# A change to a kernel

A Trainium2 kernel in raw Bass. Each change is traced through the code before it is run; then its result is given, and at the end why.

## The inputs

From the reference program:

~~~python
kernel_name = 'mk_lm_tower_d1_tok_ids256_r4_776507'
~~~

The reference program's inputs, by name, type and shape:

~~~text
x: int32 [8, 2048]
L0_tok_ple_table: float32 [32000, 512]
L0_attn_Wq_comp: float32 [64, 64]
L0_attn_Wkv_comp: float32 [64, 64]
L0_attn_Wqc: float32 [64, 48]
L0_attn_Wqr: float32 [64, 16]
L0_attn_Wkc: float32 [64, 48]
L0_attn_Wkr: float32 [64, 16]
L0_attn_Wv: float32 [64, 64]
L0_ffn_route_id: int32 [64]
L0_ffn_Wi: float32 [128, 64]
L0_ffn_bi: float32 [128]
L0_ffn_Wr: float32 [2, 16, 128, 128]
L0_ffn_br: float32 [2, 16, 128]
L0_ffn_Ws: float32 [2, 1, 128, 128]
L0_ffn_bs: float32 [2, 1, 128]
L0_ffn_Wo: float32 [64, 128]
L0_ffn_bo: float32 [64]
~~~

## The kernel

This version passes the check below.

~~~python
from contextlib import ExitStack
import concourse.bass as bass
import numpy as np
from concourse import mybir
from concourse.alu_op_type import AluOpType as ALU
ACT = mybir.ActivationFunctionType
AX = mybir.AxisListType
F32 = mybir.dt.float32
F32R = mybir.dt.float32r
BF16 = mybir.dt.bfloat16
I32 = mybir.dt.int32
P = 128
D = 64
BATCH, SEQ = 8, 2048
VOCAB, HIDDEN = 32000, 512
SLICE = 3
ROPE = 16
HID, N_LAYERS, N_EXPERTS = 128, 2, 16
ROUTED = BATCH * SEQ // 64
EPS = 1e-5
TILES = SEQ // P
QB = 512
BLOCKS = SEQ // QB
TPB = QB // P
EW = N_LAYERS * HID + N_LAYERS
WOW = 96
NEG = -1e30
def attention_chunks():
    chunks = []
    for i in range(BLOCKS):
        for kt in range(0, TPB * i, 2):
            chunks.append((i, [(kt, 0, QB, 0, ""), (kt + 1, 0, QB, QB, "")]))
        k = TPB * i
        chunks.append((i, [(k, 0, 512, 0, "edge"), (k + 1, 128, 384, 512, "edge")]))
        chunks.append((i, [(k + 2, 256, 256, 0, "edge"), (k + 3, 256, 256, 256, "full+edge")]))
    return chunks
CHUNKS = attention_chunks()
NS = len(CHUNKS)
LAST = [max(n for n, ch in enumerate(CHUNKS) if ch[0] == i) for i in range(BLOCKS)]
PBUF = 3
LAG = 2
def max_pieces():
    return [(t, g) for t in range(TILES) for g in range(t // TPB + 1)]
PIECES = max_pieces()
NM = len(PIECES)
T_EVENTS = sorted(
    [(3 * c + 4, 0, "xT", c) for c in range(BLOCKS)]
    + [(3 * c + 5, 0, "proj", c) for c in range(BLOCKS)]
    + [(3 * c + 7, 1, "kT", c) for c in range(BLOCKS)]
    + [(3 * c + 8, 1, "qT", c) for c in range(BLOCKS)]
    + [(s, 1, "mT", c) for c, s in enumerate((12, 16, NS + 2, NS + 10))]
)
NT = len(T_EVENTS)
T_ORDER = [(k, c) for _, _, _, k, c in sorted((s % NS, pt, s >= NS, k, c) for s, pt, k, c in T_EVENTS)]
T_TAIL = [(k, c) for s, _, k, c in T_EVENTS if s >= NS]
MAX_AT = {10: 2, 11: 2, 12: 1, 13: 2, 14: 2, 15: 3}
MAX_AT.update({s: 2 for s in range(16, NS + 10)})
F_EVENTS = sorted(
    [(h // 2, h % 2, "attn", i) for i, h in enumerate((8, 16, 38, 4))]
    + [((h + 2 * j) // 2, h % 2, k, c) for c, h in enumerate((18, 21, 28, 31))
       for j, k in enumerate(("x2T", "in", "mlp0", "mlp1", "out"))])
NF = len(F_EVENTS)
NF0 = 3
F_ORD = {(k, c): n for n, (_, _, k, c) in enumerate(F_EVENTS)}
F_ORD0 = {("attn", i): i for i in range(3)}
def tower_kernel(nc, ids, table, consts, rope, small, wi, wo, wr, ws, brt, bst, bi, bo, route, out):
    table_rows = table.rearrange("v (s d) -> (v s) d", d=D)
    out_v = out.rearrange("b (t p) d -> b p t d", p=P)
    with ExitStack() as ctx:
        def sb(name, shape, dt=F32):
            return ctx.enter_context(nc.sbuf_tensor(name, shape, dt))
        def bank(name, n=1):
            return ctx.enter_context(nc.psum_tensor(name, [P, 512 * n], F32))
        def sem(name):
            return ctx.enter_context(nc.semaphore(name))
        ident = sb("ident", [P, P])[:, :]
        conb = sb("conb", [P, 4 * P], BF16)
        identb, full_edge, edge, edge_q = conb[:, 0:P], conb[:, P:3 * P], conb[:, 2 * P:3 * P], conb[:, 3 * P:4 * P]
        rope_sb = sb("rope_sb", [P, 2, TILES, 2, ROPE])
        wqk = sb("wqk", [P, P])
        wv = sb("wv", [P, P])
        wi_sb = sb("wi_sb", [P, HID])
        wi_h = sb("wi_h", [P, HID], F32R)
        wi_l = sb("wi_l", [P, HID], F32R)
        wo_sb = sb("wo_sb", [P, WOW])
        experts = sb("experts", [P, N_EXPERTS + 1, EW])
        bi_sb = sb("bi_sb", [P, 1])
        bo_sb = sb("bo_sb", [P, D])
        route_i = sb("route_i", [1, 64], I32)
        route_f = sb("route_f", [1, 3, 64])
        route_e = sb("route_e", [1, 64], I32)
        rows_all = sb("rows_all", [P, P + TILES], I32)
        rows_now = sb("rows_now", [P, TILES], I32)
        gate = sb("gate", [P, 1])
        lnc = sb("lnc", [P, 3])
        G = [sb(f"G{n}", [P, TILES, D]) for n in range(2)]
        xn = [sb(f"xn{n}", [P, TILES, D]) for n in range(2)]
        stat = [sb(f"stat{n}", [P, 6, TILES]) for n in range(2)]
        Xs = [sb(f"Xs{n}", [P, TILES, P], F32R) for n in range(2)]
        XT = sb("XT", [P, QB])
        QK = sb("QK", [P, TPB, P])
        rt = sb("rt", [P, 2, TPB, 2, ROPE])
        QKs = sb("QKs", [P, TPB, 4 * D], F32R)
        QT = sb("QT", [P, QB], F32R)
        K1 = [sb(f"K1{n}", [P, SEQ], F32R) for n in range(2)]
        K2 = [sb(f"K2{n}", [P, SEQ], F32R) for n in range(2)]
        Q1 = [sb(f"Q1{n}", [P, SEQ], F32R) for n in range(2)]
        Q2 = [sb(f"Q2{n}", [P, SEQ], F32R) for n in range(2)]
        pm = [sb(f"pm{n}", [P, TPB, BLOCKS]) for n in range(2)]
        nm = [sb(f"nm{n}", [P, TPB]) for n in range(2)]
        mrow = sb("mrow", [TPB, P], F32R)
        prob_h = [sb(f"prob_h{n}", [P, 1024], F32R) for n in range(PBUF)]
        prob_l = [sb(f"prob_l{n}", [P, 1024], F32R) for n in range(PBUF)]
        prob = [sb(f"prob{n}", [P, 1024]) for n in range(2)]
        con = prob[0][:, 0:3 * P]
        sm = prob[1][0:D, 0:448]
        smc = prob[1][0:D, QB:QB + P]
        ids_i = prob[0][:, 3 * P:4 * P].bitcast(I32)
        ids_f = prob[0][:, 4 * P:6 * P].rearrange("p (n t) -> p n t", n=2)
        YS = sb("YS", [P, QB])
        rec = sb("rec", [P, TPB])
        att = sb("att", [P, TPB, D])
        H1 = [sb(f"H1{n}", [P, TILES, D]) for n in range(2)]
        H1b = sb("H1b", [P, TILES, D])
        X2s = sb("X2s", [P, TILES, P], F32R)
        X2T = sb("X2T", [P, QB], F32R)
        hid = [sb(f"hid{n}", [P, QB]) for n in range(3)]
        wexp = [sb(f"wexp{n}", [P, 2, EW]) for n in range(2)]
        O = [sb(f"O{n}", [P, TPB, D]) for n in range(2)]
        S = [bank(f"S{n}", 2) for n in range(2)]
        Y = bank("Y")
        M = bank("M")
        T = bank("T")
        F = bank("F")
        ids_in = sem("ids_in")
        load = sem("load")
        load2 = sem("load2")
        ready = sem("ready")
        folded = sem("folded")
        rows_ready = sem("rows_ready")
        gathered = sem("gathered")
        hres_in = sem("hres_in")
        ln_sum = [sem(f"ln_sum{n}") for n in range(2)]
        ln_xc = [sem(f"ln_xc{n}") for n in range(2)]
        ln_var = [sem(f"ln_var{n}") for n in range(2)]
        ln_sq = [sem(f"ln_sq{n}") for n in range(2)]
        ln_x = [sem(f"ln_x{n}") for n in range(2)]
        ln_h = [sem(f"ln_h{n}") for n in range(2)]
        ln_l = [sem(f"ln_l{n}") for n in range(2)]
        ones_in = sem("ones_in")
        turned = sem("turned")
        roped = sem("roped")
        split = sem("split")
        dup = [sem(f"dup{n}") for n in range(2)]
        mrow_in = sem("mrow_in")
        nm_ready = sem("nm_ready")
        s_full = sem("s_full")
        ph_ready, p_ready = sem("ph_ready"), sem("p_ready")
        pl_dve, pl_pool = sem("pl_dve"), sem("pl_pool")
        p_used = sem("p_used")
        y_free = sem("y_free")
        m_full, m_free = sem("m_full"), sem("m_free")
        t_full, t_free = sem("t_full"), sem("t_free")
        f_full, f_free = sem("f_full"), sem("f_free")
        h1_done = sem("h1_done")
        h1b_ready = sem("h1b_ready")
        w_in = [sem(f"w_in{n}") for n in range(2)]
        out_dma = [sem(f"out_dma{n}") for n in range(2)]
        def due(n):
            return not isinstance(n, int) or n > 0
        def t_at(k, c, b):
            tail = (k, c) in T_TAIL
            if isinstance(b, int) and b == 0 and not tail:
                return [o for o in T_ORDER if o not in T_TAIL].index((k, c))
            n = T_ORDER.index((k, c))
            if isinstance(b, int) and b == BATCH - 1 and tail:
                n = T_TAIL.index((k, c))
            return NT * (b + tail) - len(T_TAIL) + n
        def f_at(k, c, it):
            if isinstance(it, int) and it == 0:
                return F_ORD0[k, c]
            n = F_ORD[k, c]
            if isinstance(it, int) and it == BATCH and k != "attn":
                n -= sum(1 for i in range(3) if F_ORD["attn", i] < n)
            return NF * it + (NF0 - NF) + n
        def piece_at(step, tail):
            s = step + NS * tail
            if s not in MAX_AT:
                return []
            first = sum(n for x, n in MAX_AT.items() if x < s)
            return list(range(first, first + MAX_AT[s]))
        def lagging(b, par, s, lag):
            return (b, par, s - lag) if s >= lag else (b - 1, 1 - par, s - lag + NS)
        def exists(b):
            return not isinstance(b, int) or 0 <= b < BATCH
        def cut(s):
            _, parts = CHUNKS[s]
            width = parts[-1][3] + parts[-1][2]
            return width, width * 11 // 16
        def iteration(step_of, b, par):
            for s in range(NS):
                step_of(b, par, s)
        def run(eng, prologue, step_of):
            prologue()
            for b in (-2, -1, 0):
                iteration(step_of, b, b % 2)
            with eng.Fori(0, 3) as j:
                iteration(step_of, j * 2 + 1, 1)
                iteration(step_of, j * 2 + 2, 0)
            for b in (7, 8):
                iteration(step_of, b, b % 2)
        def on(b):
            if not isinstance(b, int):
                return True, True, True, True
            return 0 <= b < BATCH, 0 < b <= BATCH, -1 <= b < BATCH - 1, b < BATCH - 2
        block = ctx.enter_context(nc.Block())
        @block.sync
        def _(sp):
            def prologue():
                sp.dma_start(ids_i, ids).then_inc(ids_in, 16)
                sp.dma_start(ident, consts[:, 0:P]).then_inc(load, 16)
                sp.dma_start(con, consts[:, P:4 * P]).then_inc(load, 16)
                sp.dma_start(sm, small).then_inc(load, 16)
                sp.dma_start(rope_sb[:, :, :, :, :], rope).then_inc(load, 16)
                sp.dma_start(wi_sb[:, :], wi).then_inc(load, 16)
                sp.dma_start(route_i[:, :], route).then_inc(load2, 16)
                sp.dma_start(bi_sb[:, :], bi).then_inc(load2, 16)
                sp.dma_start(bo_sb[:, :], bo).then_inc(load2, 16)
                sp.dma_start(experts[:, N_EXPERTS, 0:2 * HID], ws).then_inc(load2, 16)
                sp.dma_start(experts[:, N_EXPERTS, 2 * HID:EW], bst).then_inc(load2, 16)
                sp.dma_start(experts[:, 0:N_EXPERTS, 0:2 * HID], wr).then_inc(load2, 16)
                sp.dma_start(experts[:, 0:N_EXPERTS, 2 * HID:EW], brt).then_inc(load2, 16)
                sp.wait_ge(ready, 1)
                sp.dma_start(wo_sb[:, 0:D], wo).then_inc(load2, 16)
            def step(b, par, s):
                attends, before, prepares, _ = on(b)
                if s == 0 and isinstance(b, int) and b == 0:
                    sp.wait_ge(ready, 4)
                if s == 13 and prepares:
                    if isinstance(b, int):
                        sp.wait_ge(gathered, 256 * (b + 2))
                    if due(b):
                        sp.wait_ge(h1b_ready, b)
                    sp.dma_start(H1[1 - par][:, :, :], G[1 - par][:, :, :]).then_inc(hres_in, 16)
                for (ev, _, k, c) in T_EVENTS:
                    if ev == s and prepares:
                        nb = b + 1
                        cols = slice(QB * c, QB * c + QB)
                        if k == "kT":
                            sp.wait_ge(t_free, t_at("kT", c, nb) + 1)
                            sp.dma_start(K2[1 - par][0:D, cols].bitcast(F32),
                                         K1[1 - par][0:D, cols].bitcast(F32)).then_inc(dup[c % 2], 16)
                        if k == "qT":
                            sp.wait_ge(t_free, t_at("qT", c, nb) + 1)
                            for dst, src in ((Q1[1 - par][0:D, cols], QT[D:P, :]), (Q1[1 - par][D:P, cols], QT[D:P, :]),
                                             (Q2[1 - par][0:D, cols], QT[0:D, :])):
                                sp.dma_start(dst.bitcast(F32), src.bitcast(F32)).then_inc(dup[c % 2], 16)
                    tail = ev - NS == s and attends
                    if (ev == s and prepares or tail) and k == "mT":
                        nb, q = (b, par) if tail else (b + 1, 1 - par)
                        sp.wait_ge(t_free, t_at("mT", c, nb) + 1)
                        sp.dma_start(Q2[q][D:D + 1, QB * c:QB * c + QB].bitcast(F32),
                                     mrow[:, :].bitcast(F32)).then_inc(mrow_in, 16)
                for (ev, _, k, c) in F_EVENTS:
                    if k == "x2T" and s == ev - 2 and before:
                        if c >= 2:
                            sp.wait_ge(f_free, f_at("mlp1", c - 2, b) + 1)
                        for r in range(2):
                            e = sp.value_load(route_e[0:1, bass.ds(8 * (b - 1) + 2 * c + r, 1)],
                                              min_val=0, max_val=N_EXPERTS)
                            sp.dma_start(wexp[c % 2][:, r, :], experts[:, bass.ds(e, 1), :].rearrange(
                                "p a n -> p (a n)")).then_inc(w_in[c % 2], 16)
                    if k == "out" and s == ev and before:
                        sp.wait_ge(f_free, f_at("out", c, b) + 1)
                        sp.dma_start(out_v[bass.ds(b - 1, 1), :, TPB * c:TPB * c + TPB, :].rearrange(
                            "a p t d -> (a p) t d"), O[c % 2][:, :, :]).then_inc(out_dma[c % 2], 16)
            run(sp, prologue, step)
            for n in range(2):
                sp.wait_ge(out_dma[n], 16 * (2 * BATCH + 1))
        @block.gpsimd
        def _(pool):
            def prologue():
                nc.gpsimd.memset(gate[:, :], 0.0)
                for n, x in enumerate((1.0 / D, EPS, -0.5)):
                    nc.gpsimd.memset(lnc[:, n:n + 1], x)
                nc.gpsimd.drain()
            def centre(n, src):
                p, st = nc.gpsimd, stat[n]
                p.tensor_tensor(st[:, 1, :], st[:, 0, :], lnc[:, 0:1].broadcast_to([P, TILES]), ALU.mult)
                p.drain()
                p.tensor_tensor(xn[n][:, :, :], src, st[:, 1, :].unsqueeze(2).broadcast_to([P, TILES, D]),
                                ALU.subtract).then_inc(ln_xc[n], 1)
            def normalise(n):
                p, st = nc.gpsimd, stat[n]
                for row, op in ((2, ALU.mult), (3, ALU.add), (4, ALU.pow)):
                    p.tensor_tensor(st[:, row + 1, :], st[:, row, :],
                                    lnc[:, row - 2:row - 1].broadcast_to([P, TILES]), op)
                    p.drain()
                p.tensor_tensor(xn[n][:, :, :], xn[n][:, :, :],
                                st[:, 5, :].unsqueeze(2).broadcast_to([P, TILES, D]), ALU.mult).then_inc(ln_x[n], 1)
            def low_part(n, xs):
                nc.gpsimd.tensor_tensor(xs[:, :, D:P], xn[n][:, :, :], xs[:, :, 0:D].bitcast(F32),
                                        ALU.subtract).then_inc(ln_l[n], 1)
            def step(b, par, s):
                attends, before, prepares, looks = on(b)
                lb, _, ls = lagging(b, par, s, 1)
                if exists(lb):
                    width, w = cut(ls)
                    pool.wait_ge(p_ready, NS * lb + ls + 1)
                    nc.gpsimd.tensor_tensor(prob_l[ls % PBUF][:, w:width], prob[ls % 2][:, w:width],
                                            prob_h[ls % PBUF][:, w:width].bitcast(F32),
                                            ALU.subtract).then_inc(pl_pool, 1)
                if s == 2 and prepares:
                    pool.wait_ge(ln_h[0], b + 2)
                    low_part(0, Xs[1 - par])
                if s == 7 and before:
                    pool.wait_ge(ln_h[1], b)
                    low_part(1, X2s)
                if s == 17 and looks:
                    pool.wait_ge(ln_sum[0], b + 3)
                    centre(0, G[par][:, :, :])
                if s == 19 and looks:
                    pool.wait_ge(ln_var[0], b + 3)
                    normalise(0)
                for (ev, _, k, c) in T_EVENTS:
                    if k == "proj" and ev == s and prepares:
                        nb = b + 1
                        pool.wait_ge(t_free, t_at("proj", c, nb) + 1)
                        r = QK[:, :, :].rearrange("p t (a d) -> p t a d", a=2)[:, :, :, D - ROPE:D]
                        cos, sin = (rope_sb[:, n, TPB * c:TPB * c + TPB] for n in range(2))
                        for half in range(2):
                            nc.gpsimd.tensor_tensor(rt[:, 1, :, :, half::2], r[:, :, :, 1 - half::2],
                                                    sin[:, :, :, half::2], ALU.mult)
                        nc.gpsimd.tensor_tensor(rt[:, 0], r, cos, ALU.mult).then_inc(turned, 1)
                        pool.wait_ge(turned, 4 * nb + c + 1)
                        nc.gpsimd.tensor_tensor(r, rt[:, 0], rt[:, 1], ALU.add).then_inc(roped, 1)
                if s == 2 and before:
                    pool.wait_ge(ln_sum[1], b)
                    centre(1, H1[1 - par][:, :, :])
                if s == 5 and before:
                    pool.wait_ge(ln_var[1], b)
                    normalise(1)
                if s == 1 and looks:
                    pool.wait_ge(rows_ready, b + 3)
                    if due(16 * (b + 1)):
                        pool.wait_ge(hres_in, 16 * (b + 1))
                    nc.gpsimd.tensor_tensor(gate[:, :], gate[:, :], gate[:, :], ALU.mult)
                if 1 <= s <= TILES and looks:
                    nc.gpsimd.indirect_dma_start(
                        out=G[par][:, s - 1, :], out_offset=None, in_=table_rows,
                        in_offset=bass.IndirectOffsetOnAxis(ap=rows_now[:, s - 1:s], axis=0),
                    ).then_inc(gathered, 16)
                if s == 12 and before:
                    pool.wait_ge(h1_done, 4 * b)
                    if not isinstance(b, int) or b > 1:
                        pool.wait_ge(f_free, f_at("out", 3, b - 1) + 1)
                    nc.gpsimd.tensor_tensor(H1b[:, :, :], H1[1 - par][:, :, :],
                                            bo_sb[:, :].unsqueeze(1).broadcast_to([P, TILES, D]),
                                            ALU.add).then_inc(h1b_ready, 1)
            run(pool, prologue, step)
        @block.scalar
        def _(act):
            def prologue():
                pass
            def relu(dst, src, bias):
                return nc.scalar.activation(dst, src, ACT.Relu, bias=bias)
            def step(b, par, s):
                attends, before, prepares, looks = on(b)
                if attends:
                    n = NS * b + s
                    i, parts = CHUNKS[s]
                    width = parts[-1][3] + parts[-1][2]
                    act.wait_ge(s_full, n + 1)
                    same = [m for m in range(NS) if m % PBUF == s % PBUF]
                    used = NS * b + s - PBUF + 1 if s >= PBUF else NS * (b - 1) + same[-1] + 1
                    if due(used):
                        act.wait_ge(p_used, used)
                    nc.scalar.activation(prob_h[s % PBUF][:, 0:width], S[s % 2][:, 0:width],
                                         ACT.Exp).then_inc(ph_ready, 1)
                for point in range(2):
                    if point == 1 and attends:
                        if due(n - 1):
                            act.wait_ge(pl_dve, n - 1)
                            act.wait_ge(pl_pool, n - 1)
                        nc.scalar.activation(prob[s % 2][:, 0:width], S[s % 2][:, 0:width],
                                             ACT.Exp).then_inc(p_ready, 1)
                    lb, _, ls = lagging(b, par, s, LAG)
                    if point == 1 and exists(lb) and ls in LAST:
                        act.wait_ge(p_used, NS * lb + ls + 1)
                        nc.scalar.activation(YS[:, :], Y[:, :], ACT.Copy).then_inc(y_free, 1)
                    for (ev, pt, k, c) in T_EVENTS:
                        tail = ev - NS == s and attends
                        if pt != point or not (ev == s and prepares or tail):
                            continue
                        nb, q = (b, par) if tail else (b + 1, 1 - par)
                        act.wait_ge(t_full, t_at(k, c, nb) + 1)
                        cols = slice(QB * c, QB * c + QB)
                        if k == "xT":
                            ins = nc.scalar.activation(XT[:, :], T[:, :], ACT.Copy)
                        if k == "proj":
                            ins = nc.scalar.activation(QK[:, :, :].rearrange("p t n -> p (t n)"), T[:, :], ACT.Copy)
                        if k == "kT":
                            ins = nc.scalar.activation(K1[q][:, cols], T[:, :], ACT.Copy)
                        if k == "qT":
                            if due(64 * (2 * nb + (c + 1) // 2)):
                                act.wait_ge(dup[(c + 1) % 2], 64 * (2 * nb + (c + 1) // 2))
                            ins = nc.scalar.activation(QT[:, :], T[:, :], ACT.Copy)
                        if k == "mT":
                            if due(16 * (4 * nb + c)):
                                act.wait_ge(mrow_in, 16 * (4 * nb + c))
                            ins = nc.scalar.activation(mrow[:, :], T[0:TPB, 0:P], ACT.Copy, scale=-1.0)
                        ins.then_inc(t_free, 1)
                    for (ev, pt, k, c) in F_EVENTS:
                        if pt != point or ev != s or not before or k in ("attn", "out"):
                            continue
                        act.wait_ge(f_full, f_at(k, c, b) + 1)
                        if k == "x2T":
                            ins = nc.scalar.activation(X2T[:, :], F[:, :], ACT.Copy)
                        if k == "in":
                            ins = relu(hid[0][:, :], F[:, :], bi_sb[:, 0:1])
                        if k in ("mlp0", "mlp1"):
                            layer = int(k[3])
                            for r in range(2):
                                ins = relu(hid[layer + 1][:, ROUTED * r:ROUTED * r + ROUTED],
                                           F[:, ROUTED * r:ROUTED * r + ROUTED],
                                           wexp[c % 2][:, r, 2 * HID + layer:2 * HID + layer + 1])
                        ins.then_inc(f_free, 1)
                if s == 2 and prepares:
                    act.wait_ge(ln_x[0], b + 2)
                    if due(NS * b):
                        act.wait_ge(p_used, NS * b)
                    nc.scalar.activation(Xs[1 - par][:, :, 0:D], xn[0][:, :, :], ACT.Copy).then_inc(ln_h[0], 1)
                if s == 3 and before:
                    act.wait_ge(ln_xc[1], b)
                    nc.scalar.activation(xn[0][:, :, :], xn[1][:, :, :], ACT.Square).then_inc(ln_sq[1], 1)
                if s == 6 and before:
                    act.wait_ge(ln_x[1], b)
                    nc.scalar.activation(X2s[:, :, 0:D], xn[1][:, :, :], ACT.Copy).then_inc(ln_h[1], 1)
                if s == 18 and looks:
                    act.wait_ge(ln_xc[0], b + 3)
                    nc.scalar.activation(xn[1][:, :, :], xn[0][:, :, :], ACT.Square).then_inc(ln_sq[0], 1)
            run(act, prologue, step)
        @block.tensor
        def _(pe):
            def prologue():
                pe.wait_ge(load, 16 * 5)
                pe.wait_ge(ready, 2)
                nc.tensor.matmul(T[:, P:P + D], sm[:, 0:P], sm[:, 256:320], start=True, stop=True)
                nc.tensor.matmul(T[:, P + D:2 * P], sm[:, P:2 * P], sm[:, 320:384], start=True, stop=True)
                nc.tensor.matmul(T[:, 2 * P:2 * P + D], smc[:, :], sm[:, 384:448], start=True,
                                 stop=True).then_inc(folded, 1)
                pe.wait_ge(ready, 3)
            def scores(b, par, s):
                n = NS * b + s
                i, parts = CHUNKS[s]
                if due(n - 1):
                    pe.wait_ge(p_ready, n - 1)
                if s == 0:
                    for d in dup:
                        pe.wait_ge(d, 128 * (b + 1))
                    pe.wait_ge(mrow_in, 16 * (4 * b + 2))
                if s == LAST[1] + 1:
                    pe.wait_ge(mrow_in, 16 * (4 * b + 3))
                if s == LAST[2] + 1:
                    pe.wait_ge(mrow_in, 16 * (4 * b + 4))
                for kt, q0, w, col, mask in parts:
                    dst = S[s % 2][:, col:col + w]
                    qs = slice(QB * i + q0, QB * i + q0 + w)
                    ks = slice(P * kt, P * kt + P)
                    nc.tensor.matmul(dst, K1[par][:, ks], Q1[par][:, qs], start=True, stop=False)
                    ins = nc.tensor.matmul(dst, K2[par][:, ks], Q2[par][:, qs], start=False, stop=not mask)
                    if mask == "edge":
                        ins = nc.tensor.matmul(dst[:, 0:P], identb, edge, start=False, stop=True)
                    if mask == "full+edge":
                        ins = nc.tensor.matmul(dst, identb, full_edge, start=False, stop=True)
                ins.then_inc(s_full, 1)
            def values(b, par, s):
                i, parts = CHUNKS[s]
                first = s == 0 or CHUNKS[s - 1][0] != i
                pe.wait_ge(ph_ready, NS * b + s + 1)
                if s == 0:
                    pe.wait_ge(ones_in, b + 1)
                if first:
                    if due(4 * b + i):
                        pe.wait_ge(y_free, 4 * b + i)
                for low in range(2):
                    if low:
                        pe.wait_ge(pl_dve, NS * b + s + 1)
                        pe.wait_ge(pl_pool, NS * b + s + 1)
                    for n, (kt, q0, w, col, _) in enumerate(parts):
                        last = s in LAST and n == len(parts) - 1 and low == 1
                        ins = nc.tensor.matmul(Y[:, q0:q0 + w], Xs[par][:, kt, :],
                                               (prob_l if low else prob_h)[s % PBUF][:, col:col + w],
                                               start=first and n == 0 and low == 0, stop=last)
                ins.then_inc(p_used, 1)
            def turn(k, c, nb, q):
                at = t_at(k, c, nb)
                if due(at):
                    pe.wait_ge(t_free, at)
                for j in range(TPB):
                    t = TPB * c + j
                    dst = T[:, P * j:P * j + P]
                    if k == "xT":
                        if j == 0 and c == 0:
                            pe.wait_ge(ln_l[0], nb + 1)
                        ins = nc.tensor.transpose(dst, Xs[q][:, t, :].bitcast(F32), ident)
                    if k == "proj":
                        if j == 0:
                            pe.wait_ge(t_free, t_at("xT", c, nb) + 1)
                        ins = nc.tensor.matmul(dst, XT[:, P * j:P * j + P], wqk[:, :], start=True, stop=True)
                    if k == "kT":
                        if j == 0:
                            pe.wait_ge(split, 4 * nb + c + 1)
                        ins = nc.tensor.transpose(dst, QKs[:, j, 2 * D:4 * D].bitcast(F32), ident)
                    if k == "qT":
                        ins = nc.tensor.transpose(dst, QKs[:, j, 0:2 * D].bitcast(F32), ident)
                if k == "mT":
                    pe.wait_ge(nm_ready, 4 * nb + c + 1)
                    ins = nc.tensor.transpose(T[0:TPB, 0:P], nm[c % 2][:, :], ident)
                ins.then_inc(t_full, 1)
            def piece(n, nb, q):
                t, g = PIECES[n]
                c = t // TPB
                if t % TPB == 0 and g == 0:
                    pe.wait_ge(dup[c % 2], 64 * (2 * nb + c // 2 + 1))
                if due(NM * nb + n):
                    pe.wait_ge(m_free, NM * nb + n)
                w = min(QB, P * (t + 1) - QB * g)
                last = g == c
                nc_w = max(w, 2 * P)
                ins = nc.tensor.matmul(M[:, 0:nc_w], Q1[q][:, P * t:P * t + P],
                                       K1[q][:, QB * g:QB * g + nc_w], start=True, stop=not last)
                if last:
                    ins = nc.tensor.matmul(M[:, w - P:w], identb, edge_q, start=False, stop=True)
                ins.then_inc(m_full, 1)
            def mlp(k, c, b):
                if due(f_at(k, c, b)):
                    pe.wait_ge(f_free, f_at(k, c, b))
                if k == "attn":
                    pe.wait_ge(y_free, 4 * b + c + 1 if c < 3 else 4 * b)
                    for j in range(TPB):
                        ins = nc.tensor.matmul(F[:, P * j:P * j + P], YS[:, P * j:P * j + P], wv[:, :],
                                               start=True, stop=True)
                if k == "x2T":
                    if c == 0:
                        pe.wait_ge(ln_l[1], b)
                    for j in range(TPB):
                        ins = nc.tensor.transpose(F[:, P * j:P * j + P], X2s[:, TPB * c + j, :].bitcast(F32), ident)
                if k == "in":
                    pe.wait_ge(f_free, f_at("x2T", c, b) + 1)
                    nc.tensor.matmul(F[:, :], wi_h[:, :], X2T[:, :], start=True, stop=False)
                    ins = nc.tensor.matmul(F[:, :], wi_l[:, :], X2T[:, :], start=False, stop=True)
                if k in ("mlp0", "mlp1"):
                    layer = int(k[3])
                    pe.wait_ge(f_free, f_at("in" if layer == 0 else "mlp0", c, b) + 1)
                    if layer == 0:
                        pe.wait_ge(w_in[c % 2], 32 * (2 * (b - 1) + c // 2 + 1))
                    for r in range(2):
                        cols = slice(ROUTED * r, ROUTED * r + ROUTED)
                        ins = nc.tensor.matmul(F[:, cols], wexp[c % 2][:, r, HID * layer:HID * layer + HID],
                                               hid[layer][:, cols], start=True, stop=True)
                if k == "out":
                    pe.wait_ge(f_free, f_at("mlp1", c, b) + 1)
                    for j in range(TPB):
                        ins = nc.tensor.matmul(F[:, P * j:P * j + WOW], hid[2][:, P * j:P * j + P],
                                               wo_sb[:, :], start=True, stop=True)
                ins.then_inc(f_full, 1)
            def step(b, par, s):
                attends, before, prepares, _ = on(b)
                if s == 0 and isinstance(b, int) and b == 0:
                    pe.wait_ge(ready, 4)
                if attends:
                    scores(b, par, s)
                todo = [(n, b + 1, 1 - par) for n in piece_at(s, 0)] if prepares else []
                todo += [(n, b, par) for n in piece_at(s, 1)] if attends else []
                half = (len(todo) + 1) // 2
                for point in range(2):
                    if point == 1:
                        lb, lpar, ls = lagging(b, par, s, LAG)
                        if exists(lb):
                            values(lb, lpar, ls)
                    now = todo[half:] if point else todo[:half]
                    if now:
                        piece(*now.pop(0))
                    for (ev, pt, k, c) in T_EVENTS:
                        if pt == point and ev == s and prepares:
                            turn(k, c, b + 1, 1 - par)
                        if pt == point and ev - NS == s and attends:
                            turn(k, c, b, par)
                    if now:
                        piece(*now.pop(0))
                    for (ev, pt, k, c) in F_EVENTS:
                        if pt == point and ev == s and (attends if k == "attn" and c < 3 else before):
                            mlp(k, c, b)
            run(pe, prologue, step)
        @block.vector
        def _(dve):
            def prologue():
                v = nc.vector
                dve.wait_ge(ids_in, 16)
                v.tensor_copy(ids_f[:, 0, :], ids_i[:, :])
                v.memset(rows_all[:, P:P + TILES].bitcast(F32), 0.0)
                v.drain()
                v.tensor_scalar(ids_f[:, 1, :], ids_f[:, 0, :], 0.0, float(VOCAB), ALU.is_lt, ALU.mult)
                v.drain()
                v.tensor_tensor(ids_f[:, 0, :], ids_f[:, 0, :], ids_f[:, 1, :], ALU.add)
                v.drain()
                v.tensor_scalar(ids_f[:, 0, :], ids_f[:, 0, :], 0.0, float(VOCAB - 1), ALU.max, ALU.min)
                v.drain()
                v.tensor_scalar(rows_all[:, 0:P], ids_f[:, 0, :], float(HIDDEN // D), float(SLICE), ALU.mult, ALU.add)
                v.drain()
                v.tensor_copy(rows_now[:, :], rows_all[:, 0:TILES]).then_inc(rows_ready, 1)
                v.memset(wo_sb[:, :], 0.0).then_inc(ready, 1)
                v.memset(wv[:, :], 0.0)
                dve.wait_ge(load, 16 * 5)
                v.tensor_scalar(smc[:, 0:D], sm[:, P:P + D], sm[:, P + D - 1:P + D], None, ALU.subtract)
                v.drain()
                v.tensor_copy(smc[:, D:P], smc[:, 0:D]).then_inc(ready, 1)
                v.tensor_copy(conb[:, 0:P], ident)
                v.tensor_copy(conb[:, P:4 * P], con)
                v.tensor_copy(wi_h[:, :], wi_sb[:, :])
                v.drain()
                v.tensor_tensor(wi_l[:, :], wi_sb[:, :], wi_h[:, :].bitcast(F32), ALU.subtract)
                dve.wait_ge(folded, 1)
                v.tensor_scalar(wqk[:, 0:D], T[:, P:P + D], D ** -0.5, None, ALU.mult)
                v.tensor_copy(wqk[:, D:P], T[:, P + D:2 * P])
                v.tensor_copy(wv[:, 0:D], T[:, 2 * P:2 * P + D])
                v.tensor_copy(wv[:, D:D + 1], ident[:, D - 1:D]).then_inc(ready, 1)
                for n in range(2):
                    v.memset(O[n][:, :, :], 0.0).then_inc(out_dma[n], 16)
                for q in (K2[0], Q2[0], K2[1], Q2[1]):
                    v.memset(q[D:P, :].bitcast(F32), 0.0)
                v.drain()
                for n in range(2):
                    v.memset(K2[n][D:D + 1, :].bitcast(F32), 1.0)
            def mlp_weights():
                v = nc.vector
                dve.wait_ge(load2, 16 * 8)
                for layer in range(N_LAYERS):
                    w = experts[:, N_EXPERTS, HID * layer:HID * layer + HID]
                    v.tensor_tensor(w, w, ident, ALU.add)
                v.drain()
                v.tensor_tensor(experts[:, 0:N_EXPERTS, :], experts[:, 0:N_EXPERTS, :],
                                experts[:, N_EXPERTS:N_EXPERTS + 1, :].broadcast_to([P, N_EXPERTS, EW]), ALU.add)
                v.tensor_copy(route_f[:, 0], route_i[:, :])
                v.drain()
                v.tensor_scalar(route_f[:, 1], route_f[:, 0], 0.0, None, ALU.is_ge)
                v.tensor_scalar(route_f[:, 2], route_f[:, 0], float(N_EXPERTS - 1), None, ALU.is_le)
                v.drain()
                v.tensor_tensor(route_f[:, 1], route_f[:, 1], route_f[:, 2], ALU.mult)
                v.tensor_scalar(route_f[:, 0], route_f[:, 0], -1.0, float(N_EXPERTS), ALU.max, ALU.min)
                v.drain()
                v.tensor_scalar(route_f[:, 0], route_f[:, 0], float(-N_EXPERTS), None, ALU.add)
                v.drain()
                v.tensor_tensor(route_f[:, 0], route_f[:, 0], route_f[:, 1], ALU.mult)
                v.drain()
                v.tensor_scalar(route_e[:, :], route_f[:, 0], float(N_EXPERTS), None, ALU.add).then_inc(ready, 1)
            def sums(n, which, src):
                nc.vector.tensor_reduce(stat[n][:, 2 * which, :], src, AX.X, ALU.add).then_inc(
                    (ln_sum if which == 0 else ln_var)[n], 1)
            def reduce_piece(n, nb):
                t, g = PIECES[n]
                c = t // TPB
                w = min(QB, P * (t + 1) - QB * g)
                dve.wait_ge(m_full, NM * nb + n + 1)
                nc.vector.tensor_reduce(pm[c % 2][:, t % TPB, g:g + 1], M[:, 0:w], AX.X, ALU.max).then_inc(m_free, 1)
                if t % TPB == TPB - 1 and g == c:
                    nc.vector.drain()
                    nc.vector.tensor_reduce(nm[c % 2][:, :], pm[c % 2][:, :, 0:c + 1], AX.X, ALU.max).then_inc(nm_ready, 1)
                    nc.vector.drain()
            def step(b, par, s):
                v = nc.vector
                attends, before, prepares, looks = on(b)
                if s == 1 and isinstance(b, int) and b == -1:
                    mlp_weights()
                if s == 0 and looks and not (isinstance(b, int) and b == -2):
                    if due(256 * (b + 2)):
                        dve.wait_ge(gathered, 256 * (b + 2))
                    v.tensor_copy(rows_now[:, :], rows_all[:, bass.ds(TILES * (b + 2), TILES)]).then_inc(rows_ready, 1)
                if s == 17 and looks:
                    dve.wait_ge(gathered, 256 * (b + 3))
                    sums(0, 0, G[par][:, :, :])
                if s == 19 and looks:
                    dve.wait_ge(ln_sq[0], b + 3)
                    sums(0, 1, xn[1][:, :, :])
                todo = [(n, b + 1) for n in piece_at(s, 0)] if prepares else []
                todo += [(n, b) for n in piece_at(s, 1)] if attends else []
                half = (len(todo) + 1) // 2
                for point in range(2):
                    for one in (todo[half:] if point else todo[:half]):
                        reduce_piece(*one)
                    lb, _, ls = lagging(b, par, s, 1)
                    if point == 0 and exists(lb):
                        _, w = cut(ls)
                        dve.wait_ge(p_ready, NS * lb + ls + 1)
                        v.tensor_tensor(prob_l[ls % PBUF][:, 0:w], prob[ls % 2][:, 0:w],
                                        prob_h[ls % PBUF][:, 0:w].bitcast(F32),
                                        ALU.subtract).then_inc(pl_dve, 1)
                    for (ev, pt, k, c) in T_EVENTS:
                        if point == 0 or not prepares:
                            continue
                        if k == "proj" and ev + 1 == s:
                            dve.wait_ge(roped, 4 * (b + 1) + c + 1)
                            if c > 0:
                                dve.wait_ge(t_full, t_at("qT", c - 1, b + 1) + 1)
                            v.tensor_copy(QKs[:, :, D:3 * D], QK[:, :, :])
                            v.drain()
                            low = QKs[:, :, :].rearrange("p t (f d) -> p t f d", f=4)[:, :, 0:4:3, :]
                            high = QKs[:, :, D:3 * D].rearrange("p t (a d) -> p t a d", a=2)
                            v.tensor_tensor(low, QK[:, :, :].rearrange("p t (a d) -> p t a d", a=2),
                                            high.bitcast(F32), ALU.subtract).then_inc(split, 1)
                        if k == "qT" and c == 3 and ev == s:
                            dve.wait_ge(t_full, t_at("xT", 3, b + 1) + 1)
                            v.memset(Xs[1 - par][:, :, D - 1:D].bitcast(F32), 1.0)
                            v.memset(Xs[1 - par][:, :, P - 1:P].bitcast(F32), 0.0).then_inc(ones_in, 1)
                    for (ev, pt, k, c) in F_EVENTS:
                        if pt != point or ev != s:
                            continue
                        if k == "attn" and (attends if c < 3 else before):
                            hb, q = (b, par) if c < 3 else (b - 1, 1 - par)
                            tiles = slice(TPB * c, TPB * c + TPB)
                            dve.wait_ge(f_full, f_at(k, c, b) + 1)
                            dve.wait_ge(hres_in, 16 * (hb + 1))
                            f = F[:, :].rearrange("p (t n) -> p t n", n=P)
                            v.reciprocal(rec[:, :].unsqueeze(2), f[:, :, D:D + 1])
                            v.drain()
                            v.tensor_tensor(att[:, :, :], f[:, :, 0:D], rec[:, :].unsqueeze(2).broadcast_to([P, TPB, D]),
                                            ALU.mult).then_inc(f_free, 1)
                            v.drain()
                            v.tensor_tensor(H1[q][:, tiles, :], att[:, :, :], H1[q][:, tiles, :],
                                            ALU.add).then_inc(h1_done, 1)
                        if k == "out" and before:
                            dve.wait_ge(f_full, f_at(k, c, b) + 1)
                            dve.wait_ge(h1b_ready, b)
                            dve.wait_ge(out_dma[c % 2], 16 * (2 * (b - 1) + c // 2 + 1))
                            f = F[:, :].rearrange("p (t n) -> p t n", n=P)
                            v.tensor_tensor(O[c % 2][:, :, :], f[:, :, 0:D], H1b[:, TPB * c:TPB * c + TPB, :],
                                            ALU.add).then_inc(f_free, 1)
                if s == 2 and before:
                    v.drain()
                    sums(1, 0, H1[1 - par][:, :, :])
                if s == 4 and before:
                    dve.wait_ge(ln_sq[1], b)
                    sums(1, 1, xn[0][:, :, :])
            run(dve, prologue, step)
_DTYPES = {"float32": F32, "int32": I32}
def shape_constants():
    k, q = np.arange(P)[:, None], np.arange(P)[None, :]
    edge = np.where(k > q, np.float32(NEG), np.float32(0))
    full = np.full((P, P), NEG, np.float32)
    consts = np.concatenate([np.eye(P, dtype=np.float32), full, edge, edge.T], axis=1)
    half = ROPE // 2
    theta = np.float32(1.0) / np.float32(10000.0) ** (np.arange(half, dtype=np.float32) / np.float32(half))
    angle = (np.arange(SEQ, dtype=np.float32)[:, None] * theta[None, :]).astype(np.float32)
    sin, cos = np.sin(angle), np.cos(angle)
    cos2 = np.repeat(cos, 2, axis=1)
    sin2 = np.stack([-sin, sin], axis=-1).reshape(SEQ, ROPE)
    tabs = np.stack([cos2, sin2]).reshape(2, TILES, P, 1, ROPE)
    tabs = np.broadcast_to(tabs, (2, TILES, P, 2, ROPE)).transpose(2, 0, 1, 3, 4)
    return np.ascontiguousarray(consts, np.float32), np.ascontiguousarray(tabs, np.float32)
def kernel(**inputs):
    import concourse.bacc as _bacc
    from concourse.bass_utils import run_bass_kernel_spmd as _run
    a = {k: np.asarray(v) for k, v in inputs.items()}
    at, ff = "L0_attn_", "L0_ffn_"
    consts, rope = shape_constants()
    wq, wkv = a[at + "Wq_comp"].T, a[at + "Wkv_comp"].T
    small = np.concatenate([wq, wq, wkv, wkv, a[at + "Wqc"], a[at + "Wqr"], a[at + "Wkc"], a[at + "Wkr"],
                            a[at + "Wv"]], axis=1)
    wit = a[ff + "Wi"].T
    arrays = {
        "ids": a["x"].reshape(P, P).T,
        "table": a["L0_tok_ple_table"],
        "consts": consts,
        "rope": rope,
        "small": small,
        "wi": np.concatenate([wit, wit], axis=0),
        "wo": a[ff + "Wo"].T,
        "wr": a[ff + "Wr"].transpose(3, 1, 0, 2).reshape(P, N_EXPERTS, N_LAYERS * HID),
        "ws": a[ff + "Ws"][:, 0].transpose(2, 0, 1).reshape(P, N_LAYERS * HID),
        "brt": a[ff + "br"].transpose(2, 1, 0),
        "bst": a[ff + "bs"][:, 0].T,
        "bi": a[ff + "bi"].reshape(P, 1),
        "bo": np.broadcast_to(a[ff + "bo"], (P, D)),
        "route": a[ff + "route_id"].reshape(1, 64),
    }
    nc = _bacc.Bacc("TRN2", target_bir_lowering=False, num_devices=1)
    feeds, args = {}, []
    for name, v in arrays.items():
        v = np.ascontiguousarray(v)
        feeds[f"in_{name}"] = v
        args.append(nc.dram_tensor(f"in_{name}", v.shape, _DTYPES[v.dtype.name], kind="ExternalInput").ap())
    args.append(nc.dram_tensor("out_0", (BATCH, SEQ, D), F32, kind="ExternalOutput").ap())
    tower_kernel(nc, *args)
    r = _run(nc, [feeds], core_ids=[0])
    return r.results[0]["out_0"]
~~~

## The check

Each version is built for the chip and then run in the instruction-level simulator with its race detector on. The run must end, and the outputs must be finite and agree with the reference within bounds. A version can fail by a data race, a semaphore race, a deadlock, NaN or inf, wrong values, a read of memory that it has not written, or a refusal by the build. The simulator fills memory that was never written with NaN and refuses most reads of bytes that still belong to an earlier tile.

## Change 1, to the kernel above

~~~diff
--- before.py
+++ after.py
@@ -53,7 +53,7 @@
 NT = len(T_EVENTS)
 T_ORDER = [(k, c) for _, _, _, k, c in sorted((s % NS, pt, s >= NS, k, c) for s, pt, k, c in T_EVENTS)]
 T_TAIL = [(k, c) for s, _, k, c in T_EVENTS if s >= NS]
-MAX_AT = {10: 2, 11: 2, 12: 1, 13: 2, 14: 2, 15: 3}
+MAX_AT = {10: 2, 11: 2, 13: 2, 14: 3, 15: 3}
 MAX_AT.update({s: 2 for s in range(16, NS + 10)})
 F_EVENTS = sorted(
     [(h // 2, h % 2, "attn", i) for i, h in enumerate((8, 16, 38, 4))]
@@ -196,7 +196,7 @@
         def cut(s):
             _, parts = CHUNKS[s]
             width = parts[-1][3] + parts[-1][2]
-            return width, width * 11 // 16
+            return width, width * 5 // 8
         def iteration(step_of, b, par):
             for s in range(NS):
                 step_of(b, par, s)
@@ -298,9 +298,6 @@
                     p.drain()
                 p.tensor_tensor(xn[n][:, :, :], xn[n][:, :, :],
                                 st[:, 5, :].unsqueeze(2).broadcast_to([P, TILES, D]), ALU.mult).then_inc(ln_x[n], 1)
-            def low_part(n, xs):
-                nc.gpsimd.tensor_tensor(xs[:, :, D:P], xn[n][:, :, :], xs[:, :, 0:D].bitcast(F32),
-                                        ALU.subtract).then_inc(ln_l[n], 1)
             def step(b, par, s):
                 attends, before, prepares, looks = on(b)
                 lb, _, ls = lagging(b, par, s, 1)
@@ -310,12 +307,6 @@
                     nc.gpsimd.tensor_tensor(prob_l[ls % PBUF][:, w:width], prob[ls % 2][:, w:width],
                                             prob_h[ls % PBUF][:, w:width].bitcast(F32),
                                             ALU.subtract).then_inc(pl_pool, 1)
-                if s == 2 and prepares:
-                    pool.wait_ge(ln_h[0], b + 2)
-                    low_part(0, Xs[1 - par])
-                if s == 7 and before:
-                    pool.wait_ge(ln_h[1], b)
-                    low_part(1, X2s)
                 if s == 17 and looks:
                     pool.wait_ge(ln_sum[0], b + 3)
                     centre(0, G[par][:, :, :])
@@ -432,12 +423,15 @@
                     nc.scalar.activation(Xs[1 - par][:, :, 0:D], xn[0][:, :, :], ACT.Copy).then_inc(ln_h[0], 1)
                 if s == 3 and before:
                     act.wait_ge(ln_xc[1], b)
+                    act.wait_ge(ln_l[0], b + 2 if prepares else BATCH)
                     nc.scalar.activation(xn[0][:, :, :], xn[1][:, :, :], ACT.Square).then_inc(ln_sq[1], 1)
-                if s == 6 and before:
+                if s == 7 and before:
                     act.wait_ge(ln_x[1], b)
                     nc.scalar.activation(X2s[:, :, 0:D], xn[1][:, :, :], ACT.Copy).then_inc(ln_h[1], 1)
                 if s == 18 and looks:
                     act.wait_ge(ln_xc[0], b + 3)
+                    if due(b):
+                        act.wait_ge(ln_l[1], b)
                     nc.scalar.activation(xn[1][:, :, :], xn[0][:, :, :], ACT.Square).then_inc(ln_sq[0], 1)
             run(act, prologue, step)
         @block.tensor
@@ -658,6 +652,9 @@
             def sums(n, which, src):
                 nc.vector.tensor_reduce(stat[n][:, 2 * which, :], src, AX.X, ALU.add).then_inc(
                     (ln_sum if which == 0 else ln_var)[n], 1)
+            def low_part(n, xs):
+                nc.vector.tensor_tensor(xs[:, :, D:P], xn[n][:, :, :], xs[:, :, 0:D].bitcast(F32),
+                                        ALU.subtract).then_inc(ln_l[n], 1)
             def reduce_piece(n, nb):
                 t, g = PIECES[n]
                 c = t // TPB
@@ -677,6 +674,12 @@
                     if due(256 * (b + 2)):
                         dve.wait_ge(gathered, 256 * (b + 2))
                     v.tensor_copy(rows_now[:, :], rows_all[:, bass.ds(TILES * (b + 2), TILES)]).then_inc(rows_ready, 1)
+                if s == 3 and prepares:
+                    dve.wait_ge(ln_h[0], b + 2)
+                    low_part(0, Xs[1 - par])
+                if s == 8 and before:
+                    dve.wait_ge(ln_h[1], b)
+                    low_part(1, X2s)
                 if s == 17 and looks:
                     dve.wait_ge(gathered, 256 * (b + 3))
                     sums(0, 0, G[par][:, :, :])
~~~

### Trace

1. The hunks.
 - `MAX_AT`: step 12 loses its piece and step 14 gains one. Touches bank M, `m_full`, `m_free`, `pm`, `nm`, and the PE and DVE lists.
 - `cut`: the share goes from 11/16 to 5/8. Touches `prob_l` and `prob`, on Pool and DVE.
 - Pool: the `low_part` definition and both calls go, with their waits on `ln_h[0]` and `ln_h[1]`.
 - ACT: a wait on `ln_l[0]` at s=3; the `X2s` copy moves from s=6 to s=7; a wait on `ln_l[1]` at s=18.
 - DVE: `low_part` is defined there and called at s=3 and s=8 behind the `ln_h` waits. Touches `xn`, `Xs`, `X2s`, `ln_l`.

2. Does `MAX_AT` still cover every piece? The chunks per block are 2, 4, 6, 8, so NS = 20. NM = 4·(1+2+3+4) = 40. The new head is 2+2+2+3+3 = 12, and steps 16..29 give 28, for 40 in all. From step 16 on the first indices are unchanged. Steps now hold: 10: 0,1; 11: 2,3; 13: 4,5; 14: 6,7,8; 15: 9,10,11. `if s not in MAX_AT: return []` handles step 12.

3. Are the pieces issued between their producers and consumers? Piece 4 is (4,0), and its wait is `dup[1] >= 64*(2*nb+1)`. That is fed by kT and qT of c=1 at steps 10 and 11, before step 13. Piece 12 stays at 16. mT c=0 at step 12 needs pieces 0..3 (step 11); mT c=1 at step 16 needs up to 11 (step 15). Could the c=3 copies meet the wait on `dup[1]` early? Their turns on PE come at steps 16 and 17, after piece 4 in PE's program order, so no.

4. Does a list of three lose one on PE? At step 14 `half` = 2: point 0 has 6 and 7, one popped before the turns and one after; point 1 has 8. All are issued. DVE reduces 6 and 7 at point 0, before its `prob_l` work, and 8 at point 1. Piece 7 waits for `m_free` from 6, and piece 8 for 7. Between them PE does proj c=3 (waiting on ACT's xT copy from step 13), x2T c=2 and `values` of chunk 12, whose `pl_dve` came at DVE step 13. No wait points forward.

5. The split: widths 1024, 896 and 512 give 640, 560 and 320. Both engines call the same `cut`, so `[0:w]` and `[w:width]` still tile the buffer, and PE waits for both `pl_dve` and `pl_pool`. This closes.

6. Operands of the moved subtraction. `xs[:, :, D:P]` is F32R in SBUF, the inputs are fp32 `xn` and a bitcast of the high half, all starting at partition 0. DVE already writes an F32R difference in `wi_l` and in `QKs`. The Trainium skill's hang with two SBUF inputs in different quadrants does not arise, since every start quadrant is 0. Names `low_part`, `before` and `prepares` are all defined inside the vector block.

7. Counts of `ln_l[0]`. Calls run for prepares: b=-1..6, eight in all. After iteration b the value is b+2, which matches PE's `nb + 1` at xT c=0 (step 4). ACT's new wait is b+2 for prepares; at b=7 and b=8 prepares is false and the value is BATCH = 8, reached at b=6. In the loop `on` returns True, so b+2 is used for 1..6. Each is reachable.

8. Counts of `ln_l[1]`. Calls run for b=1..8, value b. PE's x2T wait at step 9 is `b`. ACT at s=18 waits for b when `due(b)`: nothing at -2, -1, 0; register values 1..6 in the loop. At b=7 and 8 looks is false. Every value was posted at s=8 of the same iteration.

9. Can DVE's s=3 wait stall a chain that ACT needs? DVE waits for ACT's s=2 `Xs` copy. That copy needs `ln_x[0]` (Pool, s=19 of b-1) and `p_used >= 20b`, which is `values` of chunk 19 at PE step 1, fed by DVE step 0. Earlier in ACT step 2, `prob` waits for `pl_dve >= 20b+1`, DVE step 1. The tail mT c=2 at step 2 needs pieces up to 23, reduced at DVE step 1; PE's piece 25 before it needs reduction 24, DVE step 2. All precede DVE step 3. ACT's s=3 Square waits for `ln_l[0]` at the start of DVE step 3, and for `ln_xc[1]`, fed by DVE's s=2 sum. No cycle.

10. The same for s=8. ACT step 7 needs PE's xT c=1, kT c=0 (split at DVE step 6), piece 35 (reduction 34 at DVE step 7 point 0), `p_used` of chunk 5 (DVE step 6) and `ln_x[1]`, from Pool s=5 after DVE step 4. All earlier than DVE step 8. PE's first x2T is step 9. No cycle.

11. What did Pool's removed waits order? Pool's `centre(0)` at s=17 overwrites `xn[0]`, which ACT copied at s=2 and DVE now reads at s=3. It waits for `ln_sum[0]`, incremented by a DVE reduction issued after `low_part(0)`, which itself waited for `ln_h[0]`. The skill calls the DVE queue strict FIFO, and several reduce-piece drains and semaphore waits lie between, so both reads are covered. Likewise `centre(1)` at s=2 of the next b overwrites `xn[1]` behind `ln_sum[1]`, posted after `low_part(1)`.

12. ACT's own overwrites. Square into `xn[0]` at s=3 was formerly ordered behind Pool's low part through `ln_xc[1]`; now `act.wait_ge(ln_l[0], b + 2 if prepares else BATCH)` does it. Square into `xn[1]` at s=18 races with DVE's s=8 read unless `ln_l[1]` is waited for, which it is. Both waits sit before the Square.

13. `Xs` and `X2s` overwrites. ACT's copy waits for `p_used >= 20b`, the last `values` on `Xs[1-par]`; DVE follows through `ln_h[0]`. For `X2s`, the last transposes of the previous batch were consumed by ACT at step 15 under `f_full`, before its next s=7 copy. The DVE memset of column P-1 comes at step 17, on the same engine with drains between, and `ones_in` follows it. The high halves reach PE through ACT to DVE to `ln_l`.

14. Other Pool work near the removed waits: `prob_l` waits for `p_ready`, H1b for `h1_done`, the gathers for `hres_in` and `rows_ready`, rope for `t_free`. None relied on `ln_h`.

15. Weighing: no fault was found. The riskiest new access is DVE's read of `xn[0]` at s=3 against ACT's Square into the same buffer; the added `ln_l[0]` wait closes it, with correct counts through b=8. The forecast is that the version passes; the remaining doubt is a missed transitive ordering around `xn`.

Verdict before the run: it passes the check (chance of passing: 91 in 100).

### Result

The version passed the check.

## Why change 1 passed

A near version failed with a data race:

~~~text
RaceCondition: Single-core race (core 0)
WRITE(xn0) without proper synchronization with prior op READ(xn0) which is DVE instruction #178, but this WRITE is only synchronized with DVE instructions through #177.
Prior Instruction I-6187 : DVE TensorTensor wait:S[ln_h0]>=R[DVE_tmp_6112] out=[dt.float32r@Xs0_set+64:[[2048, 128], [128, 16], [1, 64]]] in=[dt.float32@xn0_set:[[1024, 128], [1, 1024]], dt.float32@Xs0_set:[[2048, 128], [128, 16], [1, 64]]] op=AluOpType.subtract  update:S[ln_l0]++1
[cut]
~~~

From that version to this one:

~~~diff
--- before.py
+++ after.py
@@ -424,4 +424,5 @@
                 if s == 3 and before:
                     act.wait_ge(ln_xc[1], b)
+                    act.wait_ge(ln_l[0], b + 2 if prepares else BATCH)
                     nc.scalar.activation(xn[0][:, :, :], xn[1][:, :, :], ACT.Square).then_inc(ln_sq[1], 1)
                 if s == 7 and before:
@@ -430,4 +431,6 @@
                 if s == 18 and looks:
                     act.wait_ge(ln_xc[0], b + 3)
+                    if due(b):
+                        act.wait_ge(ln_l[1], b)
                     nc.scalar.activation(xn[1][:, :, :], xn[0][:, :, :], ACT.Square).then_inc(ln_sq[0], 1)
             run(act, prologue, step)
~~~

The tightest place is `xn[0]` at s=3. DVE's new `low_part(0, Xs[1 - par])` reads it there, and ACT's Square overwrites it at the same step number on another engine. In the kernel before the change, the subtraction ran on Pool at s=2, and Pool's `centre(1, ...)` followed it on that queue; its `ln_xc[1]` increment, which ACT awaits before the Square, therefore came behind the read. With the read on DVE, `ln_xc[1]` reaches DVE no further than `ln_sum[1]`, whose reduction at s=2 is issued before `low_part(0)`.

`act.wait_ge(ln_l[0], b + 2 if prepares else BATCH)` restores the order. The near version lacks it, and its message, whose printed part does not show the writing instruction, fits that pair: the `xn0` read by the DVE TensorTensor that waits on `ln_h0` and posts `ln_l0`, against a write synchronised with DVE only through #177, one short of #178.

The `ln_l[1]` wait at s=18 is the twin for `xn[1]`. There `ln_xc[0]` descends from `sums(0, 0, ...)`, issued on DVE after the s=8 read, so an indirect order may already exist; that wait alone is not run. The rule, that an access on another engine needs a semaphore reaching its completion, comes from the message and the skill's account of independent engines.

On a chip. No chip run of this version is shown, and a pass in the simulator leaves that open.

The trace in hindsight. The forecast was right. Steps 7 and 12 decided it: counts b+2 up to 8, and the wait placed before the Square. Step 12 is false in "`xn[1]` races with DVE's s=8 read unless `ln_l[1]` is waited for": a chain of the kind step 11 uses, `low_part(1)` before the s=17 reduction, then `ln_sum[0]` and `ln_xc[0]`, already leads to the Square, and no run tests that wait alone. The recounts hold: 12 + 28 = 40 pieces, splits 640, 560 and 320, eight `ln_l[0]` calls. The pass settles, for the simulator, the doubt about ordering around `xn` and the no-cycle claims of steps 9 and 10.

To carry over. When an instruction moves to another engine, list the later overwrites of each buffer it reads and check that each writer's waits now reach the new engine past that read, rather than only up to an earlier instruction there.
